# A change to a kernel

A Trainium2 kernel in raw Bass. Each change is traced through the code before it is run; then its result is given, and at the end why.

## The inputs

The reference program's inputs, by name, type and shape:

~~~text
x: float32 [32, 128, 128]
ctx_1024: float32 [32, 128, 128]
L0_attn_ddlerp_w: float32 [128, 128]
L0_attn_mix_r: float32 [128]
L0_attn_mix_k: float32 [128]
L0_attn_mix_v: float32 [128]
L0_attn_mix_g: float32 [128]
L0_attn_mix_w: float32 [128]
L0_attn_r_w: float32 [128, 128]
L0_attn_k_w: float32 [128, 128]
L0_attn_v_w: float32 [128, 128]
L0_attn_g_w: float32 [128, 128]
L0_attn_w_w: float32 [128, 128]
L0_attn_out_w: float32 [128, 128]
L0_attn_gn_weight: float32 [128]
L0_attn_gn_bias: float32 [128]
L0_xattn_wq_w: float32 [128, 1024]
L0_xattn_wq_b: float32 [1024]
L0_xattn_wk_w: float32 [128, 1024]
L0_xattn_wk_b: float32 [1024]
L0_xattn_wv_w: float32 [128, 1024]
L0_xattn_wv_b: float32 [1024]
L0_xattn_mk: float32 [1, 128, 1024]
L0_xattn_mv: float32 [1, 128, 1024]
L0_xattn_wo_w: float32 [1024, 128]
L0_xattn_wo_b: float32 [128]
L0_ffn_router_w: float32 [8, 128]
L0_ffn_w1: float32 [8, 512, 128]
L0_ffn_b1: float32 [8, 512]
L0_ffn_w2: float32 [8, 128, 512]
L0_ffn_b2: float32 [8, 128]
L1_attn_mask: int32 [2, 256]
L1_attn_Wq: float32 [128, 128]
L1_attn_Wk: float32 [128, 128]
L1_attn_Wv: float32 [128, 128]
L1_attn_gq: float32 [8]
L1_attn_bq: float32 [8]
L1_attn_gk: float32 [8]
L1_attn_bk: float32 [8]
L1_attn_Wo: float32 [128, 128]
L1_attn_bo: float32 [128]
L1_xattn_W_proj: float32 [128, 128]
L1_xattn_b_proj: float32 [128]
L1_ffn_weight: float32 [128, 128]
L1_ffn_bias: float32 [128]
L1_ffn_delta_w: float32 [128, 4]
L1_ffn_delta_act: float32 [1]
~~~

## The kernel

This version passes the check below. Parts that the changes do not touch are left out, as marked.

~~~python
from contextlib import ExitStack
import concourse.bass as bass
from concourse import mybir
F32 = mybir.dt.float32
BF16 = mybir.dt.bfloat16
U32 = mybir.dt.uint32
I32 = mybir.dt.int32
ALU = mybir.AluOpType
ACT = mybir.ActivationFunctionType
AX = mybir.AxisListType
D = 128
T = 128
SEQS = 32
GS = 4
GROUPS = SEQS // GS
N = GS * T
H = 16
DH = D // H
DK = 64
MEM = 128
KEYS = T + MEM
E = 8
F = 512
# ... lines 24 to 29 left out
ROUND = 1.5 * 2.0 ** 23
BLK = 32
NB = D // BLK
def bcast(ap, axis, n):
# ... lines 34 to 43 stand in the diff
    "dve",
    "a_pe", "a_read", "a_th", "a_g", "a_lerp", "a_dec", "a_kv", "a_scan", "a_sr", "a_o", "a_og", "a_x",
    "b_qp", "b_kp", "b_vp", "b_k", "b_v", "b_q", "b_x",
# ... lines 47 to 52 left out
def decoder(nc, d):
    ctx = ExitStack()
    with ctx:
        def sb(name, shape, dt=F32):
            return ctx.enter_context(nc.sbuf_tensor(name, shape, dt))
        S = {n: ctx.enter_context(nc.semaphore(n)) for n in SEMS}
# ... lines 59 to 63 left out
        P = ctx.enter_context(nc.psum_tensor("P", [128, 8, 512], F32))
        ident = sb("ident", [128, 128])
# ... lines 66 to 83 left out
        wo = sb("wo", [128, 8, 128])
# ... lines 85 to 93 left out
        bias4 = sb("bias4", [128, 4, 128])
        wf = sb("wf", [128, 128])
        wqT = sb("wqT", [128, 128])
        dlt = sb("dlt", [128, 5])
        sfac = sb("sfac", [128, 5])
        pol = sb("pol", [128, 5])
        xin = sb("xin", [128, GS, 128])
# ... lines 101 to 103 left out
        xn = sb("xn", [128, GS, 128])
# ... lines 105 to 112 left out
        QT, KT, V = big1, big2, big3
        Vt = V[:, :, :].rearrange("p a n -> p (a n)").rearrange("p (b n) -> p b n", b=GS)
        hT = big1[:, :, :].rearrange("p (e c) n -> p e c n", e=2)
        R8, KV = big2, big3
        lerp = sb("lerp", [128, 5, N])
# ... lines 118 to 121 left out
        pr = sb("pr", [128, 3, 1024])
        ptS = sb("ptS", [128, 2, 1024])
        oT = sb("oT", [128, 2, 8, 128])
        nm = sb("nm", [128, 3, 8])
        rs = sb("rs", [128, 3, 8])
# ... lines 127 to 137 left out
        gT = sb("gT", [E, N])
        q1, q2, q3 = [lerp[:, k, :].rearrange("p (b n) -> p b n", b=GS) for k in range(3)]
        amax = sb("amax", [128, GS * NB])
        scl = sb("scl", [128, GS * NB])
        rscl = sb("rscl", [128, GS * NB])
        qkn = aw[:, 4:6, :].rearrange("p a n -> p (a n)").rearrange("p (b n) -> p b n", b=GS)
# ... lines 144 to 149 stand in the diff
        xfT = aw[:, 6, :]
        y = aw[:, 7, :].rearrange("p (b n) -> p b n", b=GS)
        dve_steps = [0]
        def link(eng, ins):
# ... lines 154 to 187 stand in the diff
                nc.vector.bn_stats(st[:, k, b, :], src[:, b, :]).then_inc(S["ln_st"], 1)
            for b in seqs:
                dve.wait_ge(S["ln_st"], GS * s + b + 1)
                nc.vector.bn_aggr(mvs[:, k, b, :], st[:, k, b, :]).then_inc(S["ln_mv"], 1)
            for b in seqs:
                dve.wait_ge(S["ln_mv"], GS * s + b + 1)
                nc.vector.tensor_scalar(ve[:, k, b:b + 1], mvs[:, k, b, 1:2], LN_EPS, None, ALU.add)\
                  .then_inc(S["ln_ve"], 1)
        def ln_pow(pool, s, seqs):
            for b in seqs:
                pool.wait_ge(S["ln_ve"], GS * s + b + 1)
                nc.gpsimd.tensor_tensor(rstd[:, s % 2, b:b + 1], ve[:, s % 2, b:b + 1], mhalf[:, b:b + 1], ALU.pow)\
                  .then_inc(S["ln_rs"], 1)
        def ln_tails(dve, s, seqs, src, dst, done):
            k = s % 2
            for b in seqs:
                dve.wait_ge(S["ln_rs"], GS * s + b + 1)
                nc.vector.tensor_scalar(dst[:, b, :], src[:, b, :], mvs[:, k, b, 0:1], rstd[:, k, b:b + 1],
                                        ALU.subtract, ALU.mult).then_inc(S[done], 1)
        ALL = range(GS)
        def layer_norm(dve, s, src, dst, done):
            ln_heads(dve, s, ALL, src)
            ln_tails(dve, s, ALL, src, dst, done)
# ... lines 211 to 239 left out
        def xn_channel(act, stage, bank, dst):
            act.wait_ge(S[stage + "_xtp"], 1)
            nc.scalar.copy(dst, P[:, bank, :]).then_inc(S[stage + "_xt"], 1)
        def a_bank(u):
            return P[:, 7, :]
        def b3(t):
            return t.rearrange("p (b t) -> p b t", b=GS)
        def a_use(pe, u):
            pe.wait_ge(S["a_read"], u)
# ... lines 249 to 255 stand in the diff
            nc.tensor.matmul(a_bank(1), wA[:, 0, :], XS[:, :, 0:T], start=True, stop=True).then_inc(S["a_pe"], 1)
        def a_tensor_mix(pe, i):
            a_use(pe, 2 + i)
            pe.wait_ge(S["a_lerp"], i + 1)
            nc.tensor.matmul(a_bank(2 + i), wA[:, 1 + i, :], lerp[:, i, :], start=True,
                             stop=True).then_inc(S["a_pe"], 1)
        def a_tensor_g(pe):
            a_use(pe, 6)
            pe.wait_ge(S["a_lerp"], 5)
            for b in range(GS):
                m = nc.tensor.matmul(a_bank(6)[:, b * T:(b + 1) * T], lerp[:, 4, b * T:(b + 1) * T],
                                     wA[:, 5, :], start=True, stop=True)
            m.then_inc(S["a_pe"], 1)
# ... lines 269 to 290 left out
        def a_scalar_norm(act):
            a_got(act, 0)
            nc.scalar.copy(XS[:, :, 1:T + 1], b3(a_bank(0))).then_inc(S["a_read"], 1)
        def a_scalar_dd(act):
            a_got(act, 1)
            nc.scalar.activation(aw[:, 0, :], a_bank(1), ACT.Tanh).then_inc(S["a_read"], 1)
            act.wait_ge(S["a_read"], 2)
            nc.scalar.activation(aw[:, 1, :], aw[:, 0, :], ACT.Tanh, scale=0.5).then_inc(S["a_th"], 1)
        def a_scalar_r(act):
            a_got(act, 2)
            nc.scalar.copy(aw[:, 2, :], a_bank(2)).then_inc(S["a_read"], 1)
        def a_scalar_v(act):
            a_got(act, 3)
            nc.scalar.copy(aw[:, 6, :], a_bank(3)).then_inc(S["a_read"], 1)
        def a_scalar_k(act):
            a_got(act, 4)
            nc.scalar.copy(aw[:, 0, :], a_bank(4)).then_inc(S["a_read"], 1)
        def a_scalar_w(act):
            a_got(act, 5)
            nc.scalar.activation(aw[:, 1, :], a_bank(5), ACT.Tanh, scale=0.5).then_inc(S["a_read"], 1)
        def a_scalar_g(act):
            a_got(act, 6)
            nc.scalar.activation(aw[:, 4, :], a_bank(6), ACT.Tanh, scale=0.5).then_inc(S["a_g"], 1)
            nc.scalar.copy(aw[:, 5, :], a_bank(6)).then_inc(S["a_read"], 1)
# ... lines 315 to 320 left out
        def a_sync(sp, beside_b):
# ... lines 322 to 327 left out
            for half in range(2):
                rows = slice(4 * half, 4 * half + 4)
# ... lines 330 to 353 left out
        def a_vector_diff(dve):
            dve.wait_ge(S["a_read"], 1)
            link(dve, nc.vector.tensor_tensor(b3(aw[:, 3, :]), XS[:, :, 1:T + 1], XS[:, :, 0:T], ALU.subtract))
# ... lines 357 to 361 left out
        def a_vector_mix(dve, lo, hi):
            for i in range(lo, hi):
                nc.vector.scalar_tensor_tensor(out=lerp[:, i, :], in0=aw[:, 3, :], scalar=mix[:, i:i + 1],
                                               in1=aw[:, 4, :], op0=ALU.mult, op1=ALU.add).then_inc(S["a_lerp"], 1)
        def a_vector_decay(dve):
            dve.wait_ge(S["a_read"], 6)
            link(dve, nc.vector.tensor_scalar(aw[:, 1, :], aw[:, 1, :], 0.5 * EXP_MHALF, 0.5 * EXP_MHALF,
                                              ALU.mult, ALU.add))
            nc.vector.memset(b3(aw[:, 1, :])[:, :, 0:1], 0.0).then_inc(S["a_dec"], 1)
            dve.wait_ge(S["a_dec"], 1)
        def a_vector_silu(dve):
            dve.wait_ge(S["a_read"], 7)
            link(dve, nc.vector.tensor_scalar(aw[:, 4, :], aw[:, 4, :], 0.5, 0.5, ALU.mult, ALU.add))
            link(dve, nc.vector.tensor_tensor(aw[:, 5, :], aw[:, 5, :], aw[:, 4, :], ALU.mult))
# ... lines 376 to 391 left out
        def a_vector_norm(dve):
# ... lines 393 to 395 left out
            dve.wait_ge(S["st_r"], 16)
# ... lines 397 to 400 left out
        def a_vector_out(dve):
            dve.wait_ge(S["a_pe"], 10)
            nc.vector.tensor_tensor(xin[:, :, :], xin[:, :, :], b3(a_bank(9)), ALU.add).then_inc(S["a_x"], 1)
# ... lines 404 to 416 left out
        def b_tensor_queries(pe, lo, hi, beside_c):
            for c in range(lo, hi):
                if c >= 4:
                    pe.wait_ge(S["b_q"], c - 3)
                elif beside_c:
                    pe.wait_ge(S["c_acc"], E + c)
                nc.tensor.matmul(P[:, c % 4, :], wq[:, c * 128:(c + 1) * 128], xTb, start=True, stop=True)\
                  .then_inc(S["b_qp"], 1)
        def b_tensor_keys(pe):
            for c in range(8):
                if c >= 2:
# ... lines 428 to 438 stand in the diff
            for c in range(8):
                act.wait_ge(S["b_kp"], c + 1)
                nc.scalar.activation(KT[:, c, :], P[:, 6 + c % 2, :], ACT.Identity, bias=bqk[:, 1, c:c + 1])\
                  .then_inc(S["b_k"], 1)
        def b_scalar_queries(act, lo, hi):
            for c in range(lo, hi):
# ... lines 445 to 460 stand in the diff
                    pe.wait_ge(S["b_exp"], i - 1)
                for cc in range(2):
                    for hh in range(2):
                        bank = P[:, 2 * (i % 2) + hh, :]
                        rows = slice(64 * hh, 64 * hh + 64)
                        q = QT[rows, c0 + cc, b * T:(b + 1) * T]
                        nc.tensor.matmul(bank[:, cc * KEYS:cc * KEYS + T], q, KT[rows, c0 + cc, b * T:(b + 1) * T],
                                         start=True, stop=True)
                        m = nc.tensor.matmul(bank[:, cc * KEYS + T:(cc + 1) * KEYS], q, mkT[rows, c0 + cc, :],
                                             start=True, stop=True)
# ... lines 471 to 476 stand in the diff
                    for kb in range(2):
                        m = nc.tensor.transpose(P[:, 4 + kb, h * T:(h + 1) * T],
                                                pr[:, i % 3, h * KEYS + kb * T:h * KEYS + (kb + 1) * T],
                                                ident[:, :])
# ... lines 481 to 486 left out
            def values(i):
# ... lines 488 to 490 left out
                for cc in range(2):
                    for kb in range(2):
                        for hh in range(2):
                            head = 2 * (c0 + cc) + hh
                            src = Vt[:, b, head * DK:(head + 1) * DK] if kb == 0 else mv[:, head * DK:(head + 1) * DK]
# ... lines 496 to 507 left out
            for i in range(B_UNITS + LAG_PV):
# ... lines 509 to 513 left out
                if 0 <= i - LAG_PT < B_UNITS:
# ... lines 515 to 527 stand in the diff
                    if i >= 3:
                        act.wait_ge(S["b_pt"], i - 2)
                    for h in range(4):
                        e = nc.scalar.activation(pr[:, i % 3, h * KEYS:(h + 1) * KEYS],
                                                 P[:, 2 * (i % 2) + h // 2, (h % 2) * KEYS:(h % 2 + 1) * KEYS],
                                                 ACT.Exp, bias=nm[:, i % 3, h:h + 1],
                                                 accum_out=rs[:, i % 3, h:h + 1])
                    e.then_inc(S["b_exp"], 1)
                if i >= LAG_PT:
                    u = i - LAG_PT
                    act.wait_ge(S["b_pt"], u + 1)
                    if u >= 2:
# ... lines 540 to 558 stand in the diff
            def row_max(i):
# ... lines 560 to 562 left out
                nc.vector.tensor_reduce(nm[:, i % 3, 0:4],
                                        P[:, 2 * (i % 2):2 * (i % 2) + 2, :].rearrange("p a (h k) -> p (a h) k", k=KEYS),
                                        AX.X, ALU.max, negate=True).then_inc(S["b_max"], 1)
# ... lines 566 to 572 left out
            def read_ring(key):
                n = b_ring[key]
                src = P[:, 6, 0:256]
                kind, k = key
                if kind == "pv":
# ... lines 578 to 581 left out
                    nc.vector.tensor_copy(oT[:, b % 2, c0:c0 + 2, :],
                                          src.rearrange("p (c q) -> p c q", c=2)).then_inc(S["b_ring"], 1)
# ... lines 584 to 591 left out
            for i in range(B_UNITS + LAG_PV):
# ... lines 593 to 596 left out
                if c_pending:
                    ln_tails(dve, s["C"], [c_pending.pop()], x, xn, "c_xn")
                if i >= LAG_PV:
# ... lines 600 to 607 stand in the diff
        def c_tensor(pe, nxt):
            xn_transposes(pe, "c", 4)
            pe.wait_ge(S["c_xt"], 1)
            for b in range(GS):
                m = nc.tensor.matmul(P[:, 5, b * E:(b + 1) * E], xT[:, b * T:(b + 1) * T], rw[:, :],
                                     start=True, stop=True)
            m.then_inc(S["c_lg"], 1)
            pe.wait_ge(S["ld_m"], 16 * len(loads_m))
# ... lines 616 to 656 left out
                    a_tensor_og(pe)
# ... lines 658 to 664 stand in the diff
            def hidden(e):
                for c in range(FC):
# ... lines 667 to 670 left out
                    nc.scalar.activation(hT[:, e % 2, c, :], P[:, n % 4, :], ACT.Gelu,
                                         bias=b1[:, n:n + 1]).then_inc(S["c_h"], 1)
            act.wait_ge(S["ld_m"], 16 * len(loads_m))
            hidden(0)
            hidden(1)
            act.wait_ge(S["c_gtp"], 1)
# ... lines 677 to 682 stand in the diff
                hidden(e)
            if nxt:
                xn_channel(act, "b", 7, xTb)
        def c_vector(dve, s, nxt):
# ... lines 687 to 753 left out
            dve.wait_ge(S["c_acc"], E - 1)
            for b in range(GS):
                dve.wait_ge(S["c_w2"], E + b)
# ... lines 757 to 759 left out
                dve.wait_ge(S["c_acc"], E + b)
# ... lines 761 to 763 left out
            ln_tails(dve, s["D"], ALL, x, xn, "d_xn")
        D_UNITS = 2 * GS
        H_UNITS = 2 * D_UNITS
# ... lines 767 to 773 stand in the diff
                rows = slice(64 * r, 64 * r + 64)
# ... lines 775 to 781 left out
                if i >= 2:
                    pe.wait_ge(S["h_exp"], i - 1)
# ... lines 784 to 791 left out
            def transposes(i):
# ... lines 793 to 798 left out
                m.then_inc(S["h_pt"], 1)
            def values(i):
                e, n, r = i // D_UNITS, i // 2, i % 2
                k0 = h_ring[("pv", n)]
                if r == 0:
                    if n > 0:
                        pe.wait_ge(S["h_ring"], k0)
# ... lines 806 to 816 left out
            def project(n):
                pe.wait_ge(S["h_ring"], h_ring[("wo", n)])
                nc.tensor.matmul(h_bank, oT[:, n % 2, 0, :], (wE if n >= GS else wDo)[:, :],
                                 start=True, stop=True).then_inc(S["h_wo"], 1)
            for i in range(H_UNITS + LAG_PV):
# ... lines 822 to 826 left out
                if 0 <= i - LAG_PT < H_UNITS:
# ... lines 828 to 847 stand in the diff
                    if u >= 2:
# ... lines 849 to 857 stand in the diff
                    dve.wait_ge(S["h_exp"], i - 2)
                nc.vector.tensor_reduce(nm[:, i % 3, :],
                                        P[:, 2 * (i % 2):2 * (i % 2) + 2, :].rearrange("p a (h k) -> p (a h) k", k=T),
                                        AX.X, ALU.max, negate=True).then_inc(S["h_max"], 1)
            def normalise(i):
                dve.wait_ge(S["h_exp"], i + 1)
                link(dve, nc.vector.reciprocal(ri[:, i % 3, :], rs[:, i % 3, :]))
                t = pr[:, i % 3, :].rearrange("p (h k) -> p h k", h=8)
                nc.vector.tensor_tensor(t, t, bcast(ri[:, i % 3, :], 2, T), ALU.mult).then_inc(S["h_norm"], 1)
            def read_outputs(n):
# ... lines 868 to 870 left out
                nc.vector.tensor_copy(oT[:, n % 2, 0, :], h_bank).then_inc(S["h_ring"], 1)
# ... lines 872 to 892 stand in the diff
                if i >= 5 and i % 2 == 1:
                    read_projected(i // 2 - 2)
                if 1 <= i <= H_UNITS:
# ... lines 896 to 905 stand in the diff
                    pool.wait_ge(S["h_s"], 2 * n - 2)
                if n == GS:
                    pool.wait_ge(S["in_ctxT"], 16)
# ... lines 909 to 911 left out
            def values(b):
                pool.wait_ge(S["h_pv"], 2 * b + 2)
                pool.wait_ge(S["in_ctx"], 16)
# ... lines 915 to 920 left out
            for b in range(GS):
# ... lines 922 to 928 stand in the diff
                                        bcast(mask8[:, :], 2, T), ALU.mult)
        def d_tensor(pe, nxt):
# ... lines 931 to 941 left out
            if nxt:
                pe.wait_ge(S["in_ctP"], 16)
                b_tensor_keys(pe)
            pe.wait_ge(S["d_qkn"], 1)
            for k in (1, 0):
                for b in range(GS):
                    m = nc.tensor.transpose(P[:, 4 + k, b * T:(b + 1) * T], qkn[:, b, k * 128:(k + 1) * 128],
                                            ident[:, :])
                m.then_inc(S["d_qkp"], 1)
            pe.wait_ge(S["d_q"], 1)
# ... lines 952 to 964 stand in the diff
                b_scalar_keys(act)
            act.wait_ge(S["d_qkp"], 1)
            nc.scalar.activation(kTd, P[:, 5, :], ACT.Identity, bias=gbqk[:, 3:4], scale=gbqk[:, 2:3])\
              .then_inc(S["d_k"], 1)
            act.wait_ge(S["d_qkp"], 2)
            nc.scalar.activation(qT, P[:, 4, :], ACT.Identity, bias=gbqk[:, 1:2], scale=gbqk[:, 0:1])\
              .then_inc(S["d_q"], 1)
        def d_vector(dve):
# ... lines 973 to 980 left out
            nc.vector.tensor_tensor(qkn.rearrange("p b (g c) -> p b g c", c=DH),
                                    P[:, 0:4, 0:256].rearrange("p b (g c) -> p b g c", c=DH),
                                    bcast(y3, 3, DH), ALU.mult).then_inc(S["d_qkn"], 1)
# ... lines 984 to 989 left out
        def e_tensor(pe, i):
            if 6 <= i < 6 + 2 * GS and i % 2 == 0:
                b = i // 2 - 3
                pe.wait_ge(S["e_xn"], b + 1)
                if b:
                    pe.wait_ge(S["e_xt"], b)
                nc.tensor.transpose(P[:, 7, b * T:(b + 1) * T], xn[:, b, :], ident[:, :]).then_inc(S["e_xtp"], 1)
        def e_scalar(act, b):
# ... lines 998 to 1027 stand in the diff
            (wf, d["wf"]), (dlt[:, 0:4], d["delta_w"]), (dlt[:, 4:5], bcast(d["delta_act"], 0, 128)),
            (bqk, d["bqk"].rearrange("m (c p) -> p m c", p=128)), (maskf, d["masks"].rearrange("m q k -> q m k")),
# ... lines 1030 to 1042 left out
        def load(eng, loads, sem):
            with nc.allow_non_contiguous_dma(reason="weights, once"):
                for dst, src in loads:
                    eng.dma_start(dst[tuple(slice(None) for _ in dst.shape)], src).then_inc(S[sem], 16)
        with nc.Block() as block:
            @block.sync
            def _(sp):
                sp.dma_start(xin[:, :, :], d["x"][0:GS].rearrange("b t c -> t b c")).then_inc(S["in_x"], 16)
                load(sp, loads_a, "ld_a")
                load(sp, loads_b[0:4], "ld_b")
                a_sync(sp, False)
                sp.wait_ge(S["a_pe"], 7)
                sp.dma_start(ctP.rearrange("c (b t) -> c b t", b=GS),
                             d["ctxT"][0:GS].rearrange("b c t -> c b t")).then_inc(S["in_ctP"], 16)
                load(sp, loads_b[4:], "ld_b")
                load(sp, loads_m, "ld_m")
            @block.gpsimd
            def _(pool):
                ln_pow(pool, 0, ALL)
                a_gpsimd(pool)
                ln_pow(pool, 1, ALL)
            @block.tensor
            def _(pe):
                pe.wait_ge(S["ld_a"], 16 * len(loads_a))
                a_tensor_norm(pe)
                a_tensor_dd(pe)
                for i in range(4):
                    a_tensor_mix(pe, i)
                a_tensor_g(pe)
                pe.wait_ge(S["su_dve"], 1)
                nc.tensor.transpose(P[:, 5, 0:128], xf[:, 0, :], ident[:, :]).then_inc(S["su_pe"], 1)
                a_tensor_o(pe)
                a_tensor_og(pe)
                a_tensor_out(pe)
                xn_transposes(pe, "b", 7)
                pe.wait_ge(S["ld_b"], 16 * len(loads_b))
                pe.wait_ge(S["b_xt"], 1)
                b_tensor_queries(pe, 0, 8, False)
# ... lines 1081 to 1087 stand in the diff
                nc.scalar.mul(bqs[:, :], bqk[:, 0, :], DK ** -0.5)
                nc.scalar.activation(pol[:, :], dlt[:, :], ACT.Tanh, scale=4.0).then_inc(S["su_act"], 1)
                a_scalar_norm(act)
                a_scalar_dd(act)
                a_scalar_r(act)
# ... lines 1093 to 1101 left out
                act.wait_ge(S["ld_b"], 16 * len(loads_b))
                b_scalar_queries(act, 0, 8)
                b_scalar_keys(act)
            @block.vector
            def _(dve):
                nc.vector.memset(XS[:, :, :], 0.0).then_inc(S["su_set"], 1)
                nc.vector.memset(mhalf[:, :], -0.5).then_inc(S["su_set"], 1)
# ... lines 1109 to 1115 stand in the diff
                a_vector_mix(dve, 0, 5)
                a_vector_decay(dve)
                a_vector_silu(dve)
                nc.vector.tensor_copy(identb[:, :], ident[:, :])
# ... lines 1120 to 1132 left out
                quantise(dve, xf[:, 0:1, :], wf[:, :].unsqueeze(1), 1, sfac[:, 0:4]).then_inc(S["su_dve"], 1)
# ... lines 1134 to 1139 left out
                a_vector_norm(dve)
                a_vector_out(dve)
# ... lines 1142 to 1156 stand in the diff
                                 d["ctxT"][here].rearrange("b c t -> c b t")).then_inc(S["in_ctxT"], 16)
                    if nxt:
                        following = bass.ds(g * GS + GS, GS)
# ... lines 1160 to 1173 stand in the diff
                    if nxt:
                        a_gpsimd(pool)
                        ln_pow(pool, s["B"], ALL)
                    ln_pow(pool, s["D"], ALL)
# ... lines 1178 to 1222 stand in the diff
    from concourse import mybir as _mybir
    from concourse.bass_utils import run_bass_kernel_spmd as _run
# ... lines 1225 to 1263 left out
~~~

## The check

Each version is built for the chip and then run in the instruction-level simulator with its race detector on. The run must end, and the outputs must be finite and agree with the reference within bounds. A version can fail by a data race, a semaphore race, a deadlock, NaN or inf, wrong values, a read of memory that it has not written, or a refusal by the build. The simulator fills memory that was never written with NaN and refuses most reads of bytes that still belong to an earlier tile.

## Change 1, to the kernel above

~~~diff
--- before.py
+++ after.py
@@ -34,10 +34,10 @@
     shape = list(ap.shape)
     shape.insert(axis, n)
     return ap.unsqueeze(axis).to_broadcast(shape)
-KEPT_SEMS = ("ld_a", "ld_b", "ld_m", "st_out")
+KEPT_SEMS = ("ld_a", "ld_b", "ld_m")
 SEMS = (
     "su_set", "su_dve", "su_act", "su_pe",
-    "in_x", "in_ctx", "in_ctxT", "in_ctP", "st_r", "st_v", "rep_r0", "rep_r1", "rep_v0", "rep_v1",
+    "in_x", "in_ctx", "in_ctxT", "in_ctP", "st_r", "st_v", "rep_r0", "rep_r1", "rep_v0", "rep_v1", "st_out",
     "ln_st", "ln_mv", "ln_ve", "ln_rs",
     "a_xn", "b_xn", "c_xn", "d_xn", "e_xn", "f_xn", "b_xtp", "c_xtp", "d_xtp", "e_xtp",
     "b_xt", "c_xt", "d_xt", "e_xt",
@@ -144,6 +144,7 @@
         qkq = aw[:, 6:8, :].rearrange("p a n -> p (a n)").rearrange("p (b n) -> p b n", b=GS)
         qT = lerp[:, 0, :]
         kTd = lerp[:, 1, :]
+        xnA = lerp[:, 0, :].rearrange("p (b n) -> p b n", b=GS)
         xTb = lerp[:, 2, :]
         ctP = lerp[:, 4, :]
         xf = lerp[:, 3, :].rearrange("p (b n) -> p b n", b=GS)
@@ -154,34 +155,42 @@
             dve_steps[0] += 1
             ins.then_inc(S["dve"], 1)
             eng.wait_ge(S["dve"], dve_steps[0])
-        def quantise(eng, dst, src, n, factor, b0=0):
+        def quantise_parts(eng, dst, src, n, factor):
             nb = n * NB
-            v = [t[:, b0:b0 + n, :].rearrange("p b (k c) -> p (b k) c", c=BLK) for t in (q1, q2, q3)]
+            v = [t[:, 0:n, :].rearrange("p b (k c) -> p (b k) c", c=BLK) for t in (q1, q2, q3)]
             s = src.rearrange("p b (k c) -> p (b k) c", c=BLK)
             o = dst.rearrange("p b (k c) -> p (b k) c", c=BLK)
-            blocks = slice(b0 * NB, b0 * NB + nb)
-            am, sc, rc = amax[:, blocks], scl[:, blocks], rscl[:, blocks]
-            link(eng, nc.vector.tensor_reduce(am, s, AX.X, ALU.max, apply_absolute_value=True))
-            link(eng, nc.vector.tensor_scalar(am, am, 1e-30, None, ALU.max))
-            link(eng, nc.vector.tensor_scalar(sc.bitcast(U32), am.bitcast(U32), 0x7F800000, None,
-                                              ALU.bitwise_and))
-            if n == 1:
-                link(eng, nc.vector.tensor_tensor(sc, sc, factor, ALU.mult))
-            else:
-                link(eng, nc.vector.tensor_scalar(sc, sc, factor, None, ALU.mult))
-            link(eng, nc.vector.reciprocal(rc, sc))
-            link(eng, nc.vector.tensor_tensor(v[0], s, bcast(rc, 2, BLK), ALU.mult))
-            link(eng, nc.vector.tensor_scalar(v[0], v[0], 6.0, -6.0, ALU.min, ALU.max))
-            link(eng, nc.vector.tensor_scalar(v[1].bitcast(U32), v[0].bitcast(U32), 0x7FFFFFFF, None,
-                                              ALU.bitwise_and))
-            link(eng, nc.vector.tensor_scalar(v[1], v[1], 1.0, 4.0, ALU.max, ALU.min))
-            link(eng, nc.vector.tensor_scalar(v[1].bitcast(U32), v[1].bitcast(U32), 0x7F800000, None,
-                                              ALU.bitwise_and))
-            link(eng, nc.vector.scalar_tensor_tensor(out=v[2], in0=v[1], scalar=0.5 * ROUND, in1=v[0],
-                                                     op0=ALU.mult, op1=ALU.add))
-            link(eng, nc.vector.scalar_tensor_tensor(out=v[0], in0=v[1], scalar=-0.5 * ROUND, in1=v[2],
-                                                     op0=ALU.mult, op1=ALU.add))
-            return nc.vector.tensor_tensor(o, v[0], bcast(sc, 2, BLK), ALU.mult)
+            am, sc, rc = amax[:, 0:nb], scl[:, 0:nb], rscl[:, 0:nb]
+            def scale():
+                link(eng, nc.vector.tensor_reduce(am, s, AX.X, ALU.max, apply_absolute_value=True))
+                link(eng, nc.vector.tensor_scalar(am, am, 1e-30, None, ALU.max))
+                link(eng, nc.vector.tensor_scalar(sc.bitcast(U32), am.bitcast(U32), 0x7F800000, None,
+                                                  ALU.bitwise_and))
+                if n == 1:
+                    link(eng, nc.vector.tensor_tensor(sc, sc, factor, ALU.mult))
+                else:
+                    link(eng, nc.vector.tensor_scalar(sc, sc, factor, None, ALU.mult))
+                link(eng, nc.vector.reciprocal(rc, sc))
+                link(eng, nc.vector.tensor_tensor(v[0], s, bcast(rc, 2, BLK), ALU.mult))
+            def spacing():
+                link(eng, nc.vector.tensor_scalar(v[0], v[0], 6.0, -6.0, ALU.min, ALU.max))
+                link(eng, nc.vector.tensor_scalar(v[1].bitcast(U32), v[0].bitcast(U32), 0x7FFFFFFF, None,
+                                                  ALU.bitwise_and))
+                link(eng, nc.vector.tensor_scalar(v[1], v[1], 1.0, 4.0, ALU.max, ALU.min))
+                link(eng, nc.vector.tensor_scalar(v[1].bitcast(U32), v[1].bitcast(U32), 0x7F800000, None,
+                                                  ALU.bitwise_and))
+            def rounding():
+                link(eng, nc.vector.scalar_tensor_tensor(out=v[2], in0=v[1], scalar=0.5 * ROUND, in1=v[0],
+                                                         op0=ALU.mult, op1=ALU.add))
+                link(eng, nc.vector.scalar_tensor_tensor(out=v[0], in0=v[1], scalar=-0.5 * ROUND, in1=v[2],
+                                                         op0=ALU.mult, op1=ALU.add))
+                return nc.vector.tensor_tensor(o, v[0], bcast(sc, 2, BLK), ALU.mult)
+            return scale, spacing, rounding
+        def quantise(eng, dst, src, n, factor):
+            scale, spacing, rounding = quantise_parts(eng, dst, src, n, factor)
+            scale()
+            spacing()
+            return rounding()
         def ln_heads(dve, s, seqs, src):
             k = s % 2
             for b in seqs:
@@ -249,7 +258,7 @@
         def a_tensor_norm(pe):
             pe.wait_ge(S["a_xn"], GS)
             for b in range(GS):
-                m = nc.tensor.transpose(a_bank(0)[:, b * T:(b + 1) * T], xn[:, b, :], ident[:, :])
+                m = nc.tensor.transpose(a_bank(0)[:, b * T:(b + 1) * T], xnA[:, b, :], ident[:, :])
             m.then_inc(S["a_pe"], 1)
         def a_tensor_dd(pe):
             pe.wait_ge(S["a_read"], 1)
@@ -428,11 +437,12 @@
                     pe.wait_ge(S["b_k"], c - 1)
                 nc.tensor.matmul(P[:, 6 + c % 2, :], wk[:, c * 128:(c + 1) * 128], ctP, start=True, stop=True)\
                   .then_inc(S["b_kp"], 1)
-        def b_tensor_values(pe, lo, hi):
-            for c in range(lo, hi):
-                if c >= 4:
-                    pe.wait_ge(S["b_v"], c - 3)
-                nc.tensor.matmul(P[:, c % 4, :], ctP[:, (c // 2) * T:(c // 2 + 1) * T],
+        VB = {0: 4, 1: 5, 2: 7, 3: 0, 4: 1, 5: 2, 6: 3, 7: 0}
+        def b_tensor_values(pe, chunks, before=3):
+            for c in chunks:
+                if c == 7:
+                    pe.wait_ge(S["b_v"], before + 1)
+                nc.tensor.matmul(P[:, VB[c], :], ctP[:, (c // 2) * T:(c // 2 + 1) * T],
                                  wv[:, (c % 2) * 512:(c % 2 + 1) * 512], start=True, stop=True)\
                   .then_inc(S["b_vp"], 1)
         def b_scalar_keys(act):
@@ -445,16 +455,26 @@
                 act.wait_ge(S["b_qp"], 1 + c)
                 nc.scalar.activation(QT[:, c, :], P[:, c % 4, :], ACT.Identity, bias=bqs[:, c:c + 1],
                                      scale=DK ** -0.5).then_inc(S["b_q"], 1)
-        def b_vector_values(dve, lo, hi):
-            for c in range(lo, hi):
+        def b_vector_values(dve, chunks, before=3):
+            for c in chunks:
                 b, half = c // 2, c % 2
-                dve.wait_ge(S["b_vp"], 1 + c)
-                nc.vector.tensor_tensor(Vt[:, b, half * 512:(half + 1) * 512], P[:, c % 4, :],
+                dve.wait_ge(S["b_vp"], 1 + c if c < 3 else c - 2 + before)
+                nc.vector.tensor_tensor(Vt[:, b, half * 512:(half + 1) * 512], P[:, VB[c], :],
                                         bv[:, half * 512:(half + 1) * 512], ALU.add).then_inc(S["b_v"], 1)
-        def b_tensor(pe, nxt):
-            a_beside = {4: lambda: a_tensor_norm(pe), 5: lambda: a_tensor_dd(pe), 7: lambda: a_tensor_mix(pe, 0),
-                        8: lambda: a_tensor_mix(pe, 1), 9: lambda: a_tensor_mix(pe, 2),
-                        10: lambda: a_tensor_mix(pe, 3), 11: lambda: a_tensor_g(pe)}
+        def b_tensor(pe, prev, nxt):
+            beside = {0: lambda: b_tensor_values(pe, (0,)), 1: lambda: b_tensor_values(pe, (1, 2))}
+            if prev:
+                beside.update({5: lambda: f_tensor_transposes(pe), 6: lambda: f_tensor_product(pe)})
+            def a_start():
+                if prev:
+                    pe.wait_ge(S["f_y"], 1)
+                else:
+                    pe.wait_ge(S["b_v"], 3)
+                a_tensor_norm(pe)
+            if nxt:
+                beside.update({8: a_start, 9: lambda: a_tensor_dd(pe), 11: lambda: a_tensor_mix(pe, 0),
+                               12: lambda: a_tensor_mix(pe, 1), 13: lambda: a_tensor_mix(pe, 2),
+                               14: lambda: a_tensor_mix(pe, 3), 15: lambda: a_tensor_g(pe)})
             def scores(i):
                 b, c0 = i // 4, 2 * (i % 4)
                 if i >= 2:
@@ -471,6 +491,8 @@
                 m.then_inc(S["b_s"], 1)
             def transposes(i):
                 pe.wait_ge(S["b_norm"], i + 1)
+                if i == 0:
+                    pe.wait_ge(S["b_v"], 3)
                 if i >= 1:
                     pe.wait_ge(S["b_pts"], i)
                 for h in range(4):
@@ -515,13 +537,18 @@
                     transposes(i - LAG_PT)
                 if i >= LAG_PV:
                     values(u)
-                if nxt and i in a_beside:
-                    a_beside[i]()
+                if i in beside:
+                    beside[i]()
             project(GS - 1)
-        def b_scalar(act, nxt):
-            a_beside = {4: lambda: a_scalar_norm(act), 5: lambda: a_scalar_dd(act), 7: lambda: a_scalar_r(act),
-                        8: lambda: a_scalar_v(act), 9: lambda: a_scalar_k(act), 10: lambda: a_scalar_w(act),
-                        11: lambda: a_scalar_g(act)}
+        def b_scalar(act, prev, nxt):
+            beside = {}
+            if prev:
+                beside.update({5: lambda: f_scalar(act)})
+            if nxt:
+                beside.update({8: lambda: a_scalar_norm(act), 9: lambda: a_scalar_dd(act),
+                               11: lambda: a_scalar_r(act), 12: lambda: a_scalar_v(act),
+                               13: lambda: a_scalar_k(act), 14: lambda: a_scalar_w(act),
+                               15: lambda: a_scalar_g(act)})
             for i in range(B_UNITS + LAG_PT):
                 if i < B_UNITS:
                     act.wait_ge(S["b_max"], i + 1)
@@ -540,19 +567,34 @@
                         act.wait_ge(S["b_pv"], u - 1)
                     nc.scalar.copy(ptS[:, u % 2, :], P[:, 4:6, :].rearrange("p a n -> p (a n)"))\
                       .then_inc(S["b_pts"], 1)
-                if nxt and i in a_beside:
-                    a_beside[i]()
-        def b_vector(dve, s, nxt):
+                if i in beside:
+                    beside[i]()
+        def b_vector(dve, s, prev, nxt):
             def a_first():
                 dve.wait_ge(S["in_x"], 16)
                 ln_heads(dve, s["A"], ALL, xin)
             def a_lerps():
                 a_vector_base(dve)
                 a_vector_mix(dve, 0, 2)
-            a_beside = {2: a_first, 3: lambda: ln_tails(dve, s["A"], ALL, xin, xn, "a_xn"),
-                        5: lambda: a_vector_diff(dve), 6: a_lerps, 7: lambda: a_vector_mix(dve, 2, 4),
-                        8: lambda: a_vector_mix(dve, 4, 5), 12: lambda: a_vector_decay(dve),
-                        13: lambda: a_vector_silu(dve)}
+            beside = {}
+            scale, spacing, rounding = quantise_parts(dve, xf, xf, GS, sfac[:, 4:5])
+            if prev:
+                beside.update({2: scale, 3: spacing, 4: lambda: rounding().then_inc(S["f_xq"], 1),
+                               7: lambda: f_vector_out(dve)})
+            if nxt:
+                beside.update({5: a_first, 6: lambda: ln_tails(dve, s["A"], ALL, xin, xnA, "a_xn"),
+                               9: lambda: a_vector_diff(dve), 10: a_lerps,
+                               11: lambda: a_vector_mix(dve, 2, 4), 12: lambda: a_vector_mix(dve, 4, 5),
+                               16: lambda: a_vector_decay(dve), 17: lambda: a_vector_silu(dve)})
+            def first_beside():
+                b_vector_values(dve, (0,))
+                if prev:
+                    ln_heads(dve, s["F"], ALL, y)
+            def second_beside():
+                b_vector_values(dve, (1, 2))
+                if prev:
+                    f_vector_norm(dve, s)
+            beside.update({0: first_beside, 1: second_beside})
             nc.vector.tensor_tensor(x[:, :, :], xin[:, :, :], bcast(bias4[:, 0, :], 1, GS), ALU.add)\
               .then_inc(S["b_x"], 1)
             dve.wait_ge(S["b_x"], 1)
@@ -600,8 +642,8 @@
                     if todo[0][0] == "wo":
                         read_ring(todo.pop(0))
                     read_ring(todo.pop(0))
-                if nxt and i in a_beside:
-                    a_beside[i]()
+                if i in beside:
+                    beside[i]()
             read_ring(todo.pop(0))
             assert not todo
             ln_tails(dve, s["C"], [c_pending.pop()], x, xn, "c_xn")
@@ -658,7 +700,7 @@
             if nxt:
                 xn_transposes(pe, "b", 7)
             down(E - 1)
-        def c_scalar(act, nxt):
+        def c_scalar(act, prev, nxt):
             xn_channel(act, "c", 4, xT[:, :])
             act.wait_ge(S["c_thin"], 1)
             nc.scalar.activation(rank[:, :, :], lg[:, :, :], ACT.Tanh).then_inc(S["c_th"], 1)
@@ -677,6 +719,8 @@
             nc.scalar.copy(gT[:, :], P[0:E, 4, :]).then_inc(S["c_gt"], 1)
             for e in range(2, E):
                 if nxt and e == 6:
+                    if prev:
+                        act.wait_ge(S["st_out"], 16)
                     a_scalar_o(act)
                 if nxt and e == 7:
                     a_scalar_og(act)
@@ -767,7 +811,7 @@
         h_order = [(kind, n) for n in range(2 * GS) for kind in ("pv", "wo")]
         h_ring = {key: k for k, key in enumerate(h_order)}
         h_bank = P[:, 6, 0:T]
-        def h_tensor(pe, between):
+        def h_tensor(pe, nxt):
             def scores(i):
                 e, n, r = i // D_UNITS, i // 2, i % 2
                 b = n % GS
@@ -828,20 +872,17 @@
                     transposes(i - LAG_PT)
                 if i >= LAG_PV:
                     values(u)
-                between(i)
+                e_tensor(pe, i)
+                if nxt and i == H_UNITS + 1:
+                    pe.wait_ge(S["h_exp"], H_UNITS)
+                    b_tensor_values(pe, (3, 4))
+            if nxt:
+                b_tensor_values(pe, (5,))
             project(2 * GS - 1)
+            if nxt:
+                b_tensor_values(pe, (6, 7))
         def h_scalar(act):
             for i in range(H_UNITS + LAG_PT):
-                if i < H_UNITS:
-                    act.wait_ge(S["h_max"], i + 1)
-                    if i >= 3:
-                        act.wait_ge(S["h_pt"], i - 2)
-                    for h in range(8):
-                        e = nc.scalar.activation(pr[:, i % 3, h * T:(h + 1) * T],
-                                                 P[:, 2 * (i % 2) + h // 4, (h % 4) * T:(h % 4 + 1) * T],
-                                                 ACT.Exp, bias=nm[:, i % 3, h:h + 1],
-                                                 accum_out=rs[:, i % 3, h:h + 1])
-                    e.then_inc(S["h_exp"], 1)
                 if i >= LAG_PT:
                     u = i - LAG_PT
                     act.wait_ge(S["h_pt"], u + 1)
@@ -849,9 +890,17 @@
                         act.wait_ge(S["h_pv"], u - 1)
                     nc.scalar.copy(ptS[:, u % 2, :], P[:, 4:6, :].rearrange("p a n -> p (a n)"))\
                       .then_inc(S["h_pts"], 1)
+                if i < H_UNITS:
+                    act.wait_ge(S["h_max"], i + 1)
+                    for h in range(8):
+                        e = nc.scalar.activation(pr[:, i % 3, h * T:(h + 1) * T],
+                                                 P[:, 2 * (i % 2) + h // 4, (h % 4) * T:(h % 4 + 1) * T],
+                                                 ACT.Exp, bias=nm[:, i % 3, h:h + 1],
+                                                 accum_out=rs[:, i % 3, h:h + 1])
+                    e.then_inc(S["h_exp"], 1)
                 if 6 <= i < 6 + 2 * GS and i % 2 == 0:
                     e_scalar(act, i // 2 - 3)
-        def h_vector(dve, s):
+        def h_vector(dve, s, nxt):
             def row_max(i):
                 dve.wait_ge(S["h_s"], i + 1)
                 if i >= 3:
@@ -872,21 +921,17 @@
             def read_projected(n):
                 b = n % GS
                 dve.wait_ge(S["h_wo"], n + 1)
-                nc.vector.tensor_tensor(x[:, b, :], x[:, b, :], h_bank, ALU.add)\
+                nc.vector.tensor_tensor((y if n >= GS else x)[:, b, :], x[:, b, :], h_bank, ALU.add)\
                   .then_inc(S["h_ring"], 1)
-                dve.wait_ge(S["h_ring"], h_ring[("wo", n)] + 1)
-                ln_heads(dve, s["F"] if n >= GS else s["E"], [b], x)
-            def normalised(n):
-                b = n % GS
-                if n >= GS:
-                    ln_tails(dve, s["F"], [b], x, xf, "f_xn")
-                    dve.wait_ge(S["f_xn"], b + 1)
-                else:
-                    ln_tails(dve, s["E"], [b], x, xn, "e_xn")
-                    dve.wait_ge(S["e_xn"], b + 1)
-                link(dve, nc.vector.tensor_tensor(x[:, b, :], x[:, b, :], bias4[:, 3 if n >= GS else 2, :], ALU.add))
+                if n < GS:
+                    dve.wait_ge(S["h_ring"], h_ring[("wo", n)] + 1)
+                    ln_heads(dve, s["E"], [b], x)
+            def normalised(b):
+                ln_tails(dve, s["E"], [b], x, xn, "e_xn")
+                dve.wait_ge(S["e_xn"], b + 1)
+                link(dve, nc.vector.tensor_tensor(x[:, b, :], x[:, b, :], bias4[:, 2, :], ALU.add))
             for i in range(H_UNITS + LAG_PV):
-                if i >= 6 and i % 2 == 0:
+                if 6 <= i < 6 + 2 * GS and i % 2 == 0:
                     normalised(i // 2 - 3)
                 if i < H_UNITS:
                     row_max(i)
@@ -896,10 +941,11 @@
                     normalise(i - 1)
                 if i >= LAG_PV and i % 2 == 0:
                     read_outputs(i // 2 - 2)
-                if i == H_UNITS + 1:
-                    f_vector_quantise(dve, 0)
+                if nxt and i == H_UNITS + 2:
+                    b_vector_values(dve, (3, 4))
             read_projected(2 * GS - 1)
-            normalised(2 * GS - 1)
+            if nxt:
+                b_vector_values(dve, (5, 6, 7))
         def h_gpsimd(pool, s):
             def keys(n):
                 if n >= 2:
@@ -922,7 +968,6 @@
                 values(b)
                 ln_pow(pool, s["E"], [b])
                 keys(GS + b)
-            ln_pow(pool, s["F"], ALL)
         def spread_keys(engine, keys, n):
             b = n % GS
             return engine.tensor_tensor(kM[:, n % 2, :, :], bcast(keys[:, b * T:(b + 1) * T], 1, 8),
@@ -952,13 +997,14 @@
             pe.wait_ge(S["d_vm"], 1)
             if nxt:
                 pe.wait_ge(S["b_k"], 8)
-        def d_scalar(act, nxt):
+        def d_scalar(act, prev, nxt):
             if nxt:
                 b_scalar_queries(act, 0, 5)
             xn_channel(act, "d", 4, xT[:, :])
             if nxt:
                 b_scalar_queries(act, 5, 8)
-            act.wait_ge(S["in_ctx"], 16)
+            if prev:
+                act.wait_ge(S["st_out"], 16)
             act.wait_ge(S["d_qkv"], 1)
             nc.scalar.activation(qkq[:, :, :], P[:, 0:4, 0:256], ACT.Square).then_inc(S["d_sq"], 1)
             if nxt:
@@ -998,30 +1044,31 @@
             act.wait_ge(S["e_xtp"], b + 1)
             nc.scalar.activation(xT[:, b * T:(b + 1) * T], P[:, 7, b * T:(b + 1) * T], ACT.Copy,
                                  scale=DH ** -0.5).then_inc(S["e_xt"], 1)
-        def f_tensor_transposes(pe, half):
-            pe.wait_ge(S["f_xq"], half + 1)
-            if half:
-                pe.wait_ge(S["f_t"], 1)
-            for b in (2 * half, 2 * half + 1):
+        def f_tensor_transposes(pe):
+            pe.wait_ge(S["f_xq"], 1)
+            for b in range(GS):
                 m = nc.tensor.transpose(P[:, 7, b * T:(b + 1) * T], xf[:, b, :], ident[:, :])
             m.then_inc(S["f_tp"], 1)
         def f_tensor_product(pe):
-            pe.wait_ge(S["f_t"], 2)
+            pe.wait_ge(S["f_t"], 1)
             for b in range(GS):
-                m = nc.tensor.matmul(P[:, 5, b * T:(b + 1) * T], xfT[:, b * T:(b + 1) * T], wqT[:, :],
+                m = nc.tensor.matmul(P[:, 7, b * T:(b + 1) * T], xfT[:, b * T:(b + 1) * T], wqT[:, :],
                                      start=True, stop=True)
             m.then_inc(S["f_mm"], 1)
-        def f_scalar(act, half):
-            cols = slice(2 * half * T, (2 * half + 2) * T)
-            act.wait_ge(S["f_tp"], half + 1)
-            nc.scalar.copy(xfT[:, cols], P[:, 7, cols]).then_inc(S["f_t"], 1)
-        def f_vector_quantise(dve, half):
-            pair = xf[:, 2 * half:2 * half + 2, :]
-            quantise(dve, pair, pair, 2, sfac[:, 4:5], 2 * half).then_inc(S["f_xq"], 1)
+        def f_scalar(act):
+            act.wait_ge(S["f_tp"], 1)
+            nc.scalar.copy(xfT, P[:, 7, :]).then_inc(S["f_t"], 1)
+        def f_vector_norm(dve, s):
+            ln_tails(dve, s["F"], ALL, y, xf, "f_xn")
+            dve.wait_ge(S["f_xn"], GS)
+            link(dve, nc.vector.tensor_tensor(y, y, bcast(bias4[:, 3, :], 1, GS), ALU.add))
         def f_vector_out(dve):
             dve.wait_ge(S["f_mm"], 1)
-            nc.vector.tensor_tensor(y, x[:, :, :], P[:, 5, :].rearrange("p (b n) -> p b n", b=GS), ALU.add)\
+            nc.vector.tensor_tensor(y, y, P[:, 7, :].rearrange("p (b n) -> p b n", b=GS), ALU.add)\
               .then_inc(S["f_y"], 1)
+        def f_store(sp, rows):
+            sp.wait_ge(S["f_y"], 1)
+            sp.dma_start(d["out"][rows].rearrange("b t c -> t b c"), y).then_inc(S["st_out"], 16)
         loads_a = [
             (ident, d["ident"]), (wA, d["wA"].rearrange("m c e -> c m e")), (mix, d["mix"].rearrange("m c -> c m")),
             (gnw, bcast(d["gn"][0], 0, 128)), (gnb, bcast(d["gn"][1], 0, 128)),
@@ -1081,7 +1128,7 @@
                 pe.wait_ge(S["in_ctP"], 16)
                 b_tensor_keys(pe)
                 pe.wait_ge(S["b_q"], 8)
-                b_tensor_values(pe, 0, 8)
+                b_tensor_values(pe, (3, 4, 5, 6, 7), 0)
             @block.scalar
             def _(act):
                 act.wait_ge(S["ld_a"], 16 * len(loads_a))
@@ -1109,7 +1156,7 @@
                 nc.vector.memset(vm[:, :, :, :], 0.0)
                 dve.wait_ge(S["su_set"], 2)
                 dve.wait_ge(S["in_x"], 16)
-                layer_norm(dve, 0, xin, xn, "a_xn")
+                layer_norm(dve, 0, xin, xnA, "a_xn")
                 dve.wait_ge(S["ld_a"], 16 * len(loads_a))
                 a_vector_diff(dve)
                 a_vector_base(dve)
@@ -1142,15 +1189,14 @@
                 dve.wait_ge(S["a_x"], 1)
                 layer_norm(dve, 1, xin, xn, "b_xn")
                 dve.wait_ge(S["ld_b"], 16 * len(loads_b))
-                b_vector_values(dve, 0, 8)
+                b_vector_values(dve, (3, 4, 5, 6, 7), 0)
         nc.all_engine_barrier(sems_to_clear=all_sems)
-        def group(g, nxt):
+        def group(g, prev, nxt):
             dve_steps[0] = 0
-            s = {n: k for k, n in enumerate("ACBDEF" if nxt else "CDEF")}
+            s = {n: k for k, n in enumerate(("F" if prev else "") + ("ACBDE" if nxt else "CDE"))}
             with nc.Block() as block:
                 @block.sync
                 def _(sp):
-                    sp.wait_ge(S["st_out"], 16 * g)
                     here = bass.ds(g * GS, GS)
                     sp.dma_start(ctk[:, :, :], d["ctx"][here].rearrange("b t c -> t b c")).then_inc(S["in_ctx"], 16)
                     sp.dma_start(ctT[:, :].rearrange("c (b t) -> c b t", b=GS),
@@ -1160,14 +1206,19 @@
                         sp.wait_ge(S["b_x"], 1)
                         sp.dma_start(xin[:, :, :], d["x"][following].rearrange("b t c -> t b c"))\
                           .then_inc(S["in_x"], 16)
+                    if prev:
+                        f_store(sp, bass.ds(g * GS - GS, GS))
+                    if nxt:
                         a_sync(sp, True)
                         sp.wait_ge(S["a_pe"], 7)
                         sp.dma_start(ctP.rearrange("c (b t) -> c b t", b=GS),
                                      d["ctxT"][following].rearrange("b c t -> c b t")).then_inc(S["in_ctP"], 16)
-                    sp.wait_ge(S["f_y"], 1)
-                    sp.dma_start(d["out"][here].rearrange("b t c -> t b c"), y).then_inc(S["st_out"], 16)
+                    if prev:
+                        sp.wait_ge(S["st_out"], 16)
                 @block.gpsimd
                 def _(pool):
+                    if prev:
+                        ln_pow(pool, s["F"], ALL)
                     if nxt:
                         ln_pow(pool, s["A"], ALL)
                     ln_pow(pool, s["C"], ALL)
@@ -1178,45 +1229,49 @@
                     h_gpsimd(pool, s)
                 @block.tensor
                 def _(pe):
-                    b_tensor(pe, nxt)
+                    b_tensor(pe, prev, nxt)
                     c_tensor(pe, nxt)
                     d_tensor(pe, nxt)
-                    h_tensor(pe, lambda i: e_tensor(pe, i))
-                    f_tensor_transposes(pe, 0)
-                    if nxt:
-                        b_tensor_values(pe, 0, 6)
-                    f_tensor_transposes(pe, 1)
-                    if nxt:
-                        b_tensor_values(pe, 6, 8)
-                    f_tensor_product(pe)
+                    h_tensor(pe, nxt)
                 @block.scalar
                 def _(act):
-                    b_scalar(act, nxt)
-                    c_scalar(act, nxt)
-                    d_scalar(act, nxt)
+                    b_scalar(act, prev, nxt)
+                    c_scalar(act, prev, nxt)
+                    d_scalar(act, prev, nxt)
                     h_scalar(act)
-                    f_scalar(act, 0)
-                    f_scalar(act, 1)
                 @block.vector
                 def _(dve):
-                    b_vector(dve, s, nxt)
+                    b_vector(dve, s, prev, nxt)
                     c_vector(dve, s, nxt)
                     d_vector(dve)
-                    h_vector(dve, s)
-                    if nxt:
-                        b_vector_values(dve, 0, 2)
-                    f_vector_quantise(dve, 1)
-                    if nxt:
-                        b_vector_values(dve, 2, 8)
-                    f_vector_out(dve)
+                    h_vector(dve, s, nxt)
             nc.all_engine_barrier(sems_to_clear=all_sems)
-        with nc.Fori(0, GROUPS - 1) as g:
-            group(g, True)
-        group(GROUPS - 1, False)
+        group(0, False, True)
+        with nc.Fori(1, GROUPS - 1) as g:
+            group(g, True, True)
+        group(GROUPS - 1, True, False)
+        dve_steps[0] = 0
         with nc.Block() as block:
             @block.sync
             def _(sp):
-                sp.wait_ge(S["st_out"], 16 * GROUPS)
+                f_store(sp, slice(SEQS - GS, SEQS))
+                sp.wait_ge(S["st_out"], 16)
+            @block.gpsimd
+            def _(pool):
+                ln_pow(pool, 0, ALL)
+            @block.tensor
+            def _(pe):
+                f_tensor_transposes(pe)
+                f_tensor_product(pe)
+            @block.scalar
+            def _(act):
+                f_scalar(act)
+            @block.vector
+            def _(dve):
+                ln_heads(dve, 0, ALL, y)
+                f_vector_norm(dve, {"F": 0})
+                quantise(dve, xf, xf, GS, sfac[:, 4:5]).then_inc(S["f_xq"], 1)
+                f_vector_out(dve)
 def kernel(**inputs):
     import numpy as _np
     import concourse.bacc as _bacc
~~~

### Trace

1. Diff in order.
- `st_out` moves from the kept semaphores to the cleared list.
- `xnA` is new on `lerp[:, 0]`.
- `quantise` splits into `scale`, `spacing`, `rounding`.
- `a_tensor_norm` reads `xnA`.
- V chunks use the table `VB`. Chunks 0..2 run in B (banks 4, 5, 7), chunks 3..7 in the tail of H (banks 0, 1, 2, 3, 0).
- F moves into the next group's B, on bank 7, with residual `y` = `aw[:, 7]`.
- A shifts later by three or four units.
- `c_scalar` and `d_scalar` wait on `st_out`; the `in_ctx` wait of `d_scalar` goes.
- `h_scalar` copies `ptS` before the exps and drops an `h_pt` wait.
- `h_vector` writes `y` for n >= 4.
- The loop is peeled at group 0, and a final block runs F once more.

2. V counts. Group: chunks 0, 1, 2 wait `b_vp` 1, 2, 3. Chunks 3..7 wait `c - 2 + 3` = 4..8. Prologue with `before=0`: 1..5. PE issues exactly these counts after each clear. Chunk 7 reuses bank 0 and waits `before + 1`, so `b_v` is 4 in a group and 1 in the prologue: in both cases chunk 3 has been read. The counts agree.

3. Does chunk 0, 1 or 2 collide with B's own banks? Transposes write banks 4 and 5 from unit 0. `if i == 0: pe.wait_ge(S["b_v"], 3)` stands before them, and DVE reads chunks 1 and 2 at its i=1 without needing transposes(0). The same wait puts the V writes of chunks 0..2 before PE's `values`. Bank 7 next gets `f_tensor_transposes`, behind that wait too. Without `prev`, `a_start` waits `b_v` 3 itself.

4. Tail of H. H_UNITS is 16. `read_outputs(i // 2 - 2)` must reach n=7 at i=18, which needs values(15) at i=18, so LAG_PV is 3 and the loop covers 0..18. PE at i=17 waits `h_exp` 16, which means every exp, and through `h_max` every row maximum, has finished with banks 0..3. Chunks 3 and 4 then take banks 0 and 1, and chunk 5 bank 2. `project(7)` needs `read_outputs(7)`, which DVE does at i=18 before chunks 3 and 4. DVE's `read_projected(7)` waits only on `project(7)`. PE then issues 6 and 7, and the wait for `b_v` 4 is met by chunk 3. No cycle.

5. Is V (`big3`) free at that point? The alias KV belongs to A, whose last product is waited through `a_pe` 10 before `a_x`, ahead of B's norm. Some KV accessors are in lines left out; the printed order does not contradict it. `ctP` = `lerp[:, 4]` must last until the next B's i=1. Its next writer is `a_vector_mix(dve, 4, 5)` at DVE i=12, after DVE has consumed `b_vp` 3. The F scratch is `lerp` 0..2 and `xf` is 3, so it stays intact.

6. `h_scalar`: does `pr[:, i % 3]` still have its guard? exp(i) needs transposes(i-3), that is `h_pt` >= i-2. The copy now before it waits `h_pt >= u + 1`, with u = i - LAG_PT. LAG_PT is left out, but any lag up to 2 gives at least i-1, and 3 gives i-2; i=3 is covered in each case. Deadlock? At i=5 with lag 2, Act waits transposes(3), which needs normalise(3), which needs exp(3), already done. PE scores(5) needs exp(3). DVE row_max(4) needs scores(4). It moves. At i=6, `e_tensor` needs `normalised(0)`, and Act reaches `e_scalar` after exp(6), whose scores PE issued earlier in its own i=6.

7. F numerics. Before: x += projection, xf = LN(x), x += bias3, y = x + product. Now y = x + projection at i=13, 15, 17 and after the loop, for b=0..3. `normalised(b)` at i=6, 8, 10, 12 has already added bias 2. The next group normalises `y` into `xf`, waits `f_xn` 4, adds bias 3 and adds the product. Equal values. `x` is rewritten at the start of B, but `y` is separate.

8. LN counters. In a middle group F=0, A=1, C=2, B=3, D=4, E=5. F heads are at i=0, tails at i=1; A heads at i=5, tails at i=6. Could C's first head come before A's? Sequence 0's last unit is 3, whose values arrive at i=6, and its `wo` is read before the next pv, at i=7. A's increments precede C's. C shares slot 0 with F, finished at i=1. Pool follows F, A, C. Group 0 and the last group use their own maps in the same order.

9. F chain in B. `rounding` increments `f_xq` at DVE i=4. PE transposes at i=5, Act copies to `xfT`, and PE multiplies at i=6 after `f_t`, into bank 7, already read. DVE adds at i=7, and PE's `a_start` waits `f_y` before touching bank 7. `xfT` = `aw[:, 6]` is next written by `a_scalar_v`, behind `a_pe` 4, later on PE than the product. `xf` is overwritten by mix 3 at i=11, after `f_mm`.

10. `xnA` on `lerp[:, 0]`: the last read of `v[0]` is the unlinked last instruction of `rounding`, and the overwrite is A's tails at i=6. Between them DVE waits `ln_rs`, fed by bn_stats queued after that read on a strict FIFO queue. PE's read of `xnA` ends before `a_read` 1, which `a_vector_diff` waits for before mix 0. In the prologue the same wait serves.

11. A's shift. PE mixes at 11, 12, 13, 14 need lerp 1, 2, 3, 4; DVE makes two at i=10 and two at 11. G at 15 needs the fifth, made at 12. Act writes `aw[:, 4]` only after G, hence after all mixes. Decay at 16 needs `a_read` 6 from Act 14; silu at 17 needs 15. DVE's range reaches 18.

12. `y` and its store. The store reads `aw[:, 7]` after `f_y`. The printed overwriter is Square into `qkq` = `aw[:, 6:8]`, behind `act.wait_ge(S["st_out"], 16)`. The removed `in_ctx` wait ordered the previous store through SP, so its purpose is replaced; Act reads no `ctk` in the printed lines. `a_scalar_o` has a `st_out` wait as well. Whether a left-out A step on DVE or Pool writes `aw[:, 7]` without following Act cannot be seen. H's `y` writes come after Square in data order.

13. `st_out` reset: SP waits 16 before the barrier whenever a store was issued, so no increment can land after the clear. Each store follows a fresh zero. The final block resets `dve_steps`, runs F with s=0 and stores rows 28..31; groups 1..7 store rows 0..27. All eight sets are written.

14. Weighing: no fault follows from the printed lines. The riskiest new access is the delayed `y` store against later writers of `aw[:, 7]`, closed by the `st_out` wait before Square. The remaining doubt lies in A lines left out. The forecast is a pass.

Verdict before the run: it passes the check (chance of passing: 80 in 100).

### Result

The version passed the check.

## Why change 1 passed

A near version failed with a data race:

~~~text
PsumBankConflict: PSUM bank conflict (core 0): PE WRITE(P) and the earlier DVE READ(P) both use PSUM bank 0, partitions 0-31, and nothing orders them: the earlier instruction is DVE instruction #522 and engine PE is only synchronized with DVE instructions through #521.
Prior Instruction I-3252 : DVE TensorTensor wait:S[b_vp]>=1 out=[dt.float32@big3_set+1536:[[4096, 128], [1, 512]]] in=[dt.float32@P_set:[[4096, 128], [1, 512]], dt.float32@bv_set+512:[[1024, 128], [1, 512]]] op=AluOpType.add  update:S[b_v]++1
[cut]
~~~

From that version to this one:

~~~diff
--- before.py
+++ after.py
@@ -439,8 +439,8 @@
                   .then_inc(S["b_kp"], 1)
         VB = {0: 4, 1: 5, 2: 7, 3: 0, 4: 1, 5: 2, 6: 3, 7: 0}
-        def b_tensor_values(pe, chunks):
+        def b_tensor_values(pe, chunks, before=3):
             for c in chunks:
                 if c == 7:
-                    pe.wait_ge(S["b_v"], 1)
+                    pe.wait_ge(S["b_v"], before + 1)
                 nc.tensor.matmul(P[:, VB[c], :], ctP[:, (c // 2) * T:(c // 2 + 1) * T],
                                  wv[:, (c % 2) * 512:(c % 2 + 1) * 512], start=True, stop=True)\
@@ -456,8 +456,8 @@
                 nc.scalar.activation(QT[:, c, :], P[:, c % 4, :], ACT.Identity, bias=bqs[:, c:c + 1],
                                      scale=DK ** -0.5).then_inc(S["b_q"], 1)
-        def b_vector_values(dve, chunks):
+        def b_vector_values(dve, chunks, before=3):
             for c in chunks:
                 b, half = c // 2, c % 2
-                dve.wait_ge(S["b_vp"], 1 + c - (3 if c >= 3 else 0))
+                dve.wait_ge(S["b_vp"], 1 + c if c < 3 else c - 2 + before)
                 nc.vector.tensor_tensor(Vt[:, b, half * 512:(half + 1) * 512], P[:, VB[c], :],
                                         bv[:, half * 512:(half + 1) * 512], ALU.add).then_inc(S["b_v"], 1)
@@ -1129,5 +1129,5 @@
                 b_tensor_keys(pe)
                 pe.wait_ge(S["b_q"], 8)
-                b_tensor_values(pe, (3, 4, 5, 6, 7))
+                b_tensor_values(pe, (3, 4, 5, 6, 7), 0)
             @block.scalar
             def _(act):
@@ -1190,5 +1190,5 @@
                 layer_norm(dve, 1, xin, xn, "b_xn")
                 dve.wait_ge(S["ld_b"], 16 * len(loads_b))
-                b_vector_values(dve, (3, 4, 5, 6, 7))
+                b_vector_values(dve, (3, 4, 5, 6, 7), 0)
         nc.all_engine_barrier(sems_to_clear=all_sems)
         def group(g, prev, nxt):
~~~

It holds because the V chunks of one group are issued in two places that share `b_vp` and `b_v`, and the waits count both. In B, PE's `b_tensor_values(pe, (0,))` and `b_tensor_values(pe, (1, 2))` raise `b_vp` to 3, DVE's `first_beside` and `second_beside` raise `b_v` to 3, and nothing clears either before the tail of H. There `dve.wait_ge(S["b_vp"], 1 + c if c < 3 else c - 2 + before)` with `before=3` makes chunks 3 to 7 wait for 4 to 8. `pe.wait_ge(S["b_v"], before + 1)` makes chunk 7, which reuses bank 0, wait for 4, so chunk 3 has been read. The prologue issues only five chunks on cleared semaphores and passes 0, giving 1 to 5 and 1.

The near version used the prologue's counts everywhere. Its message shows DVE #522 with `wait:S[b_vp]>=1` and output `big3_set+1536`; 1536 is 3 × 512, so this is chunk 3 reading bank 0. In a group both waits for 1 were already met by chunk 0. The PE write is likely chunk 7, and #521 likely `read_outputs(7)`, which PE reached through `project(2 * GS - 1)`.

The deciding rule, that two engines on one bank and quadrant must be ordered, is in the message and on the skill's PSUM page. The pass settles nothing about the chip (not run).

The trace in hindsight. Step 2 decided it: it recounted both semaphores for the group (4 to 8, and 4) and the prologue (1 to 5, and 1), exactly what the near version got wrong. The last step named the `y` store as the riskiest access; the near run shows that the V count was an equally easy place to break.

Step 5 (other users of KV), step 6 (LAG_PT), step 8 (when C's first head comes) and step 12 (A steps that might write `aw[:, 7]`) rested partly on left-out lines. The pass settles these for the simulator's check only.

To carry over. When one run of chunks is split over two phases that share a semaphore with no clear between, recount every wait of the later phase from the value the earlier phase leaves, separately for a prologue that skips the earlier phase, and check any bank that is reused.
